# A change to a kernel

A Trainium2 kernel in raw Bass. Each change is traced through the code before it is run; then its result is given, and at the end why.

## The inputs

From the reference program:

~~~python
kernel_name = 'mk_early_fusion_d2_tok_img512_r4_e7622a'
~~~

The reference program's inputs, by name, type and shape:

~~~text
x: float32 [16, 3, 96, 96]
txt: float32 [16, 512, 128]
L0_tok_w: float32 [128, 768]
L0_tok_b: float32 [128]
L0_attn_W1: float32 [128, 640]
L0_attn_b1: float32 [640]
L0_attn_W2: float32 [256, 128]
L0_attn_b2: float32 [128]
L0_attn_gamma: float32 [2, 128]
L0_attn_beta: float32 [2, 128]
L0_attn_norm_scale: float32 []
L0_ffn_W_router: float32 [128, 32]
L0_ffn_b_router: float32 [32]
L0_ffn_W_up: float32 [8, 128, 341]
L0_ffn_b_up: float32 [8, 341]
L0_ffn_W_down: float32 [32, 341, 128]
L0_ffn_b_down: float32 [32, 128]
L1_attn_Wqkv: float32 [384, 128]
L1_attn_gamma: float32 [384]
L1_attn_beta: float32 [384]
L1_attn_Wproj: float32 [128, 128]
L1_attn_bproj: float32 [128]
L1_ffn_ln_scale: float32 [128]
L1_ffn_ln_bias: float32 [128]
L1_ffn_shared_in_w: float32 [512, 128]
L1_ffn_shared_out_w: float32 [128, 256]
L1_ffn_shared_out_b: float32 [128]
L1_ffn_expert_in_w: float32 [512, 128]
L1_ffn_expert_out_weight: float32 [8, 128, 256]
L1_ffn_expert_out_bias: float32 [8, 128]
L1_ffn_group_gate_w: float32 [2, 128]
L1_ffn_expert_gate_w: float32 [8, 128]
L1_ffn_group_bias: float32 [2]
L1_ffn_expert_bias: float32 [8]
~~~

## The kernel

This version passes the check below. Parts that the changes do not touch are left out, as marked.

~~~python
import concourse.bass as bass
from concourse import mybir
from contextlib import ExitStack
import numpy as np
F32 = mybir.dt.float32
BF16 = mybir.dt.bfloat16
I32 = mybir.dt.int32
F32R = mybir.dt.float32r
ALU = mybir.AluOpType
ACT = mybir.ActivationFunctionType
AX = mybir.AxisListType
B = 16
P = 128
TEXT = 512
PATCHES = 36
S = TEXT + PATCHES
NT = B * S
HALF = S // 2
# ... lines 19 to 22 left out
NGRP = 4
SEG = NT // NGRP
SEGP = -(-SEG // 32) * 32
# ... lines 26 to 29 left out
PTILES = 2 * SLOTS // P
# ... lines 31 to 36 left out
ROWW = P + NE
# ... lines 38 to 41 left out
CT = 3
CH = CT * P
TILES = -(-NT // CH) * CT
CHUNKS = TILES // CT
NTP = TILES * P
NEX = 8
BIAS_ROWS = NE + EXPAND // P
COLS = {}
def _columns():
    at = 0
# ... lines 52 to 54 left out
        COLS[name] = (at, n)
# ... lines 56 to 58 left out
MTILES = [(0, 128), (128, 128), (256, ROPE - 256)]
# ... lines 60 to 66 left out
def layernorm(nc, k, H, XN, variants, tag, gain=None):
    sets = NGRP
    with ExitStack() as st:
        sb = lambda n, s, d: st.enter_context(nc.sbuf_tensor(f"{tag}_{n}", s, d))
        ps = lambda n, s: st.enter_context(nc.psum_tensor(f"{tag}_{n}", s, F32))
        nv = len(variants)
        sq = [sb(f"square{g}", [P, S], F32) for g in range(NGRP)]
        rstd = [sb(f"rstd{v}", [P, HALF], F32) for v in range(nv)]
        rstd_parts = [[[sb(f"rstd{v}{part}{i}", [P, HALF], F32R) for part in range(2)] for v in range(nv)] for i in range(2)]
        eps = [sb(f"eps{v}", [P, 1], F32) for v in range(nv)]
        xc_ps = [ps(f"centred{j}", [P, 512]) for j in range(3)]
        var_ps = ps("var", [P, 512])
        bc_ps = [ps(f"bcast{j}", [P, 2, 512]) for j in range(2)]
        centred, evacuated, squared, var_done, std_done, rstd_done, bc_done, scaled, joined, eps_set = (
            k["ln_sems"][n][0] for n in LN_TOTALS)
# ... lines 82 to 85 left out
        block = st.enter_context(nc.Block())
        def tokens(t, i, g, j):
            at = (g * NGRP + i) * S + j * HALF
            return t[:, at:at + HALF]
        def whole(t, i, g):
            at = (g * NGRP + i) * S
            return t[:, at:at + S]
        @block.tensor
        def _(pe):
            def center(i, n):
                c = 8 * i + n
                if c >= 3:
                    pe.wait_ge(evacuated, evacuated0 + c - 2)
                nc.tensor.matmul(xc_ps[c % 3][:, 0:HALF], k["center"][:], tokens(H, i, n // 2, n % 2),
                                 start=True, stop=True).then_inc(centred, 1)
            def variance(i):
                for g in range(NGRP):
                    if g % 2 == 0:
                        pe.wait_ge(squared, squared0 + 2 * i + g // 2 + 1)
                    else:
                        pe.wait_ge(evacuated, evacuated0 + 8 * i + 2 * g + 2)
                    if g == 0 and i > 0:
                        pe.wait_ge(std_done, std0 + nv * i)
                    for j in range(2):
                        last = nc.tensor.matmul(var_ps[32 * g:32 * g + 32, 0:HALF], k["mean_rows"][:, j, :],
                                                sq[g][:, j * HALF:(j + 1) * HALF], start=j == 0, stop=j == 1)
                last.then_inc(var_done, 1)
# ... lines 113 to 121 left out
                        last = nc.tensor.matmul(bc_ps[m % 2][:, j, 0:HALF], k["pick_row_r"][32 * g:32 * g + 32, j, :],
                                                rstd_parts[i % 2][v][part][32 * g:32 * g + 32, :], start=part == 0, stop=part == 1)
# ... lines 124 to 213 left out
        sem = lambda n: nc.alloc_semaphore(f"in_{n}")
# ... lines 215 to 220 left out
        img_in, text_in, const_in, embedded, evacuated, bias_in, cut, laid = (
            sem(n) for n in ("image", "text", "const", "embedded", "evacuated", "bias", "cut", "laid"))
        half = B * PATCHES // 2
        Hb = H[:, 0:NT].rearrange("p (b s) -> p b s", b=B)
        block = st.enter_context(nc.Block())
# ... lines 226 to 246 left out
        def _(act):
            for name, src in consts:
                act.dma_start(k[name][:], x[src]).then_inc(const_in, 16)
            act.wait_ge(const_in, 16 * len(consts))
            at, _ = COLS["tok_b"]
            for j in range(2):
                act.wait_ge(embedded, j + 1)
                nc.scalar.activation(Hb[:, 8 * j:8 * j + 8, 0:PATCHES],
                                     emb[j][:, 0:half].rearrange("p (b s) -> p b s", b=8),
                                     ACT.Identity, bias=k["cols"][:, at:at + 1]).then_inc(evacuated, 1)
        @block.tensor
        def _(pe):
            pe.wait_ge(img_in, 32)
            for j in range(2):
                for t in range(TOK_K):
                    last = nc.tensor.matmul(emb[j][:, 0:half], tok_w[:, t, :], patches[:, t, j * half:(j + 1) * half],
                                            start=t == 0, stop=t == TOK_K - 1)
                last.then_inc(embedded, 1)
# ... lines 265 to 278 left out
            nc.vector.tensor_copy(k["pick_row_r"][:], k["pick_row"][:])
    nc.clear_and_free_semaphores([img_in, text_in, const_in, embedded, evacuated, bias_in, cut, laid])
def gated_attention(nc, k, x, H, HN, moe_d):
    used = []
    with ExitStack() as st:
        sb = lambda n, s, d=F32: st.enter_context(nc.sbuf_tensor(f"ga_{n}", s, d))
        ps = lambda n, s: st.enter_context(nc.psum_tensor(f"ga_{n}", s, F32))
        sem = lambda n: used.append(nc.alloc_semaphore(f"ga_{n}")) or used[-1]
# ... lines 287 to 312 left out
        met, hs_low, qk_low, w_cut = sem("met"), sem("hs_low"), sem("qk_low"), sem("w_cut")
        tail0, tail = MTILES[2]
# ... lines 315 to 323 left out
        block = st.enter_context(nc.Block())
# ... lines 325 to 339 left out
        def _(pe):
# ... lines 341 to 374 left out
            def score(b, p, g, first=False):
                j, mt = divmod(g, 3)
                m0, rows = MTILES[mt]
# ... lines 378 to 441 left out
        def _(act):
# ... lines 443 to 463 left out
            def kernel_of(b, g, first=False):
                j, mt = divmod(g, 3)
                _, rows = MTILES[mt]
# ... lines 467 to 507 left out
        def _(pool):
# ... lines 509 to 522 left out
            def add(b, g, first=False):
                _, rows = MTILES[g % 3]
# ... lines 525 to 558 left out
        def _(dve):
            def rotate(b, g, first=False):
                j, mt = divmod(g, 3)
                _, rows = MTILES[mt]
# ... lines 563 to 566 left out
                xs = scores[g % 2][0:rows, :, 0:HALF]
# ... lines 568 to 573 left out
            def low_of(b, p, n):
                whole, parts = ((q, q_parts[p]), (key, key_parts[p]))[n]
# ... lines 576 to 603 left out
            nc.vector.tensor_tensor(W1p[1][:], W1[:], W1p[0][:], ALU.subtract).then_inc(w_cut, 1)
# ... lines 605 to 610 left out
            with dve.Fori(0, (B - 2) // 2) as i:
                units(2 * i + 1, 1)
                units(2 * i + 2, 0)
            units(B - 1, 1, final=True)
            residual(B - 1)
    nc.clear_and_free_semaphores(used)
def moe_first(nc, k, x, H, moe_d):
# ... lines 618 to 715 stand in the diff
        blk_i = sb("blk_i", [P, 1], I32)
        PAIR = 2 * BLK
        PAIRS = (ROUNDS + 1) // 2
        above = sb("above", [P, SEGP], BF16)
        neg_thr, balance, cut_at = (sb(n, [P, 1]) for n in ("neg_thr", "balance", "cut_at"))
# ... lines 721 to 730 left out
        row = sb("row", [P, 2], I32)
# ... lines 732 to 734 left out
        n_round_f = sb("n_round_f", [1, 1])
        n_round = sb("n_round", [1, 1], I32)
        lst_i = sb("lst_i", [NE, SLOTS], I32)
        lst = sb("lst", [NE, SLOTS])
# ... lines 739 to 746 stand in the diff
        group_row = k["group_row"]
        BITS = 30
        EARLY = 23
        N1 = 2
# ... lines 751 to 753 left out
        ON_ACT = SEGP - ON_DVE
        keys = sb("keys", [P, SEGP])
# ... lines 756 to 761 left out
        trial_set, by_dve, by_act, trial_summed = (sem(n) for n in ("trial_set", "by_dve", "by_act", "trial_summed"))
        thr_known, signed, met_dve = sem("thr_known"), sem("signed"), sem("met_dve")
        block = st.enter_context(nc.Block())
        @block.vector
        def _(dve):
            chain = [0]
            def link(ins):
                chain[0] += 1
                ins.then_inc(step, 1)
                dve.wait_ge(step, chain[0])
            dve.sem_inc(id_free, 1)
# ... lines 773 to 787 stand in the diff
                nc.vector.tensor_scalar(mark[:], PR[:], cand[:].bitcast(F32), None, ALU.is_ge, ALU.add, accum_out=cnt[:]).then_inc(counted, 1)
                dve.wait_ge(summed, i + 1)
                nc.vector.scalar_tensor_tensor(won[:], tot[:, 0:1], float(TOPK), bit[:], ALU.is_ge, ALU.mult).then_inc(step, 1)
                dve.wait_ge(step, at + 2)
                nc.vector.tensor_tensor(found[:], found[:], won[:], ALU.bitwise_or).then_inc(step, 1)
                nc.vector.tensor_single_scalar(bit[:], bit[:], 1, ALU.logical_shift_right).then_inc(step, 1)
                dve.wait_ge(step, at + 4)
            link(nc.vector.tensor_single_scalar(V[:].bitcast(I32), PR[:].bitcast(I32), LOW, ALU.logical_shift_right))
            link(nc.vector.tensor_copy(keys[:], V[:].bitcast(I32)))
            nc.vector.memset(keys[:, SEG:SEGP], -1.0).then_inc(trial_set, 1)
# ... lines 798 to 851 left out
            with dve.Fori(0, steps) as i:
# ... lines 853 to 865 left out
                nc.vector.tensor_tensor(tok[:], tok[:], wanted[:, bass.ds(2 * i, 2), :], ALU.mult).then_inc(step, 1)
                dve.wait_ge(id_free, i + 1)
                dve.wait_ge(step, at + 7)
                nc.vector.tensor_copy(row[:], to_row[:, bass.ds(2 * i, 2)])
                nc.vector.tensor_tensor(ids[:], tok[:], filler[:, bass.ds(2 * i, 2), :], ALU.add).then_inc(step, 1)
                dve.wait_ge(step, at + 8)
                dve.sem_inc(id_ready, 1)
            dve.wait_ge(lists_in, 16)
            nc.vector.tensor_copy(lst[:], lst_i[:]).then_inc(lists_f, 1)
            dve.wait_ge(turned, 1)
            by_pair = idx_ps[:].rearrange("p t (q m) -> p t q m", m=2)
            for o, parts in enumerate((((0, P, 0, 2), (0, 64, 2, 3)), ((64, P, 2, 3), (0, P, 3, PTILES)))):
                for p0, p1, t0, t1 in parts:
                    src = by_pair[p0:p1, t0:t1, :, o]
                    nc.vector.tensor_copy(gather_idx[p0:p1, t0:t1, :], src)
# ... lines 881 to 888 stand in the diff
                    act.wait_ge(trial_summed, i)
# ... lines 890 to 895 stand in the diff
                pe.wait_ge(counted, i + 1)
                nc.tensor.matmul(tot[:, 0:1], k["same_expert"][:], cnt[:], start=True, stop=True).then_inc(summed, 1)
            for i in range(EARLY):
                pe.wait_ge(by_act, i + 1)
# ... lines 900 to 902 left out
            total(0, counted, summed)
            pe.wait_ge(counted, 2)
            nc.tensor.matmul(blk_ps[:], open_[:], k["ident"][:], start=True, stop=True).then_inc(summed, 1)
            pe.wait_ge(left_known, 1)
            left = nc.tensor.value_load(n_left[0:1, 0:1], min_val=1, max_val=BITS - EARLY)
            with pe.Fori(0, left) as i:
                total(i, counted2, summed2)
            pe.wait_ge(counted, N1 + 1)
            nc.tensor.matmul(tot[:, 1:2], k["same_expert"][:], n_gt[:], start=True, stop=True)
            nc.tensor.matmul(tot[:, 2:3], k["earlier_group"][:], n_eq[:], start=True, stop=True).then_inc(summed, 1)
# ... lines 913 to 918 stand in the diff
                    last = nc.tensor.matmul(idx_ps[p0:p0 + n, 2 * o + t, :], lst[:, s0:s0 + n], k["ident"][0:NE, 0:NE], start=True, stop=True)
# ... lines 920 to 926 stand in the diff
                q0 = slice(32 * g, 32 * g + 32)
# ... lines 928 to 933 stand in the diff
            sp.wait_ge(lists_in, 16)
        @block.gpsimd
        def _(pool):
            nc.gpsimd.iota(desc_i[:], pattern=[[1, SEGP]], base=0, channel_multiplier=0).then_inc(desc_done, 1)
            pool.wait_ge(desc_done, 1)
            nc.gpsimd.tensor_scalar(desc[:], desc_i[:], -1.0, group_row[:, 3:4], ALU.mult, ALU.add).then_inc(desc_done, 1)
            pool.wait_ge(rounds_known, 1)
            steps = nc.gpsimd.value_load(n_round[0:1, 0:1], min_val=1, max_val=PAIRS)
            with pool.Fori(0, steps) as i:
                pool.wait_ge(id_ready, i + 1)
                pool.sem_inc(met, 1)
                for p in range(2):
                    nc.gpsimd.indirect_dma_start(out=slots_d, out_offset=bass.IndirectOffsetOnAxis(ap=row[:, p:p + 1], axis=0),
                                                 in_=ids[:, p, :], in_offset=None, bounds_check=NE * BLOCKS - 1,
                                                 oob_is_err=False).then_inc(id_sent, 16)
# ... lines 949 to 951 left out
def run_experts(nc, k, x, gather_idx, scatter_idx, rows_d, y_d):
    with ExitStack() as st:
        sb = lambda n, s, d=F32: st.enter_context(nc.sbuf_tensor(f"ex_{n}", s, d))
        ps = lambda n, s: st.enter_context(nc.psum_tensor(f"ex_ps_{n}", s, F32))
        sem = lambda n: st.enter_context(nc.semaphore(f"ex_s_{n}"))
        PAIRS = NE // 2
        LEAD = 3 * P
        rows = [sb(f"rows{p}", [P, PTILES, ROWW]) for p in range(4)]
# ... lines 960 to 970 left out
        turned, xt_out, up_done, hid_done, y_done, y_out, y_free, met_act = (
            sem(n) for n in ("turned", "xt_out", "up_done", "hid_done", "y_done", "y_out", "y_free", "met_act"))
        sums = y_d.rearrange("c r d -> (c r) d")
        STEP = 4
        block = st.enter_context(nc.Block())
        @block.sync
        def _(sp):
            with sp.Fori(0, PAIRS // STEP) as i:
                for m in range(STEP):
                    q = i * STEP + m
                    if m % 2 == 0:
                        sp.wait_ge(up_done, 6 * (q - 2) + 24)
                        sp.dma_start(up[m // 2][:], x["up"][bass.ds(i * 2 + m // 2, 1), :, :].rearrange("a h f -> h (a f)")).then_inc(up_in[m // 2], 16)
                    for o in range(2):
                        sp.wait_ge(y_done, 2 * q + o + 1)
                        sp.dma_start(down[o][:], x["down"][bass.ds(2 * q + o, 1)].rearrange("a p t d -> p (a t) d")).then_inc(down_in[o], 16)
# ... lines 987 to 1019 left out
                    last = nc.tensor.transpose(xt_ps[o][:, n * P:(n + 1) * P], rows[r][:, t, 0:P], k["ident"][:])
# ... lines 1021 to 1055 left out
        def _(act):
# ... lines 1057 to 1059 left out
            with act.Fori(0, PAIRS // STEP) as i:
                for m in range(STEP):
                    q = i * STEP + m
                    for o in range(2):
# ... lines 1064 to 1071 left out
                        for f, (_, rows_f) in enumerate(FT):
                            act.wait_ge(up_done, 3 * e + f + 1 + 24)
                            bias = k["cols"][0:rows_f, bass.ds(at + (i * 2 + m // 2) * 3 + f, 1)]
# ... lines 1075 to 1077 left out
        def _(dve):
            dve.sem_inc(y_out, 6)
            for q in range(PAIRS):
                for o in range(2):
                    e = 2 * q + o
                    dve.wait_ge(y_done, e + 3)
                    dve.wait_ge(y_free, q + 1)
                    for t, (p0, _, n) in enumerate(PAIR_TILES[o]):
                        at = 2 * o + t
                        prob = rows[q % 4][p0:p0 + n, at, P + e:P + e + 1]
                        nc.vector.tensor_scalar(y[q % 2][p0:p0 + n, at, :], y_ps[o][p0:p0 + n, t, :], prob, None, ALU.mult).then_inc(y_out, 1)
def add_rows(nc, k, H, y_d):
    with ExitStack() as st:
        sem = lambda n: st.enter_context(nc.semaphore(f"ar_{n}"))
        NBUF = 4
        rows = [[st.enter_context(nc.sbuf_tensor(f"ar_rows{p}{q}", [P, 5, P], F32)) for q in range(2)] for p in range(NBUF)]
        out_ps = [st.enter_context(nc.psum_tensor(f"ar_ps{p}", [P, 2, 512], F32)) for p in range(NBUF)]
        turned, summed, joined = sem("turned"), sem("summed"), sem("joined")
        loaded = [sem(f"loaded{p}") for p in range(NBUF)]
        tail = S - 4 * P
        block = st.enter_context(nc.Block())
        @block.sync
        def _(sp):
            sp.sem_inc(turned, NBUF)
            with sp.Fori(0, B // NBUF) as i:
                for p in range(NBUF):
                    c = NBUF * i + p
                    sp.wait_ge(turned, c + 1)
                    for q in range(2):
                        at = c * S
                        sp.dma_start(rows[p][q][:, 0:4, :], y_d[q][bass.ds(at, 4 * P), :].rearrange("(t p) d -> p t d", p=P)).then_inc(loaded[p], 16)
                        sp.dma_start(rows[p][q][0:tail, 4, :], y_d[q][bass.ds(at + 4 * P, tail), :]).then_inc(loaded[p], 16)
        @block.gpsimd
        def _(pool):
            with pool.Fori(0, B // NBUF) as i:
                for p in range(NBUF):
                    pool.wait_ge(loaded[p], 64 * i + 64)
                    for n, t in ((P, slice(0, 4)), (tail, slice(4, 5))):
                        last = nc.gpsimd.tensor_tensor(rows[p][0][0:n, t], rows[p][0][0:n, t], rows[p][1][0:n, t], ALU.add)
                    last.then_inc(joined, 1)
        @block.tensor
        def _(pe):
            pe.sem_inc(summed, NBUF)
            with pe.Fori(0, B // NBUF) as i:
                for p in range(NBUF):
                    c = NBUF * i + p
                    pe.wait_ge(joined, c + 1)
                    pe.wait_ge(summed, c + 1)
                    for t in range(4):
                        nc.tensor.transpose(out_ps[p][:, 0, t * P:(t + 1) * P], rows[p][0][:, t, :], k["ident"][:])
                    nc.tensor.transpose(out_ps[p][:, 1, 0:tail], rows[p][0][0:tail, 4, :], k["ident"][0:tail, 0:tail]).then_inc(turned, 1)
        @block.vector
        def _(dve):
            with dve.Fori(0, B // NBUF) as i:
                for p in range(NBUF):
                    c = NBUF * i + p
                    dve.wait_ge(turned, NBUF + c + 1)
                    for at, n, bank in ((0, 4 * P, 0), (4 * P, tail, 1)):
                        hb = H[:, bass.ds(c * S + at, n)]
                        last = nc.vector.tensor_tensor(hb, hb, out_ps[p][:, bank, 0:n], ALU.add)
                    last.then_inc(summed, 1)
MAGIC = float(1 << 23)
UPWARD = 1.0 + 2.0 ** -23
def spiking_attention(nc, k, x, H):
    with ExitStack() as st:
        sb = lambda n, s, d=F32: st.enter_context(nc.sbuf_tensor(f"sa_{n}", s, d))
        QKV = sb("qkv", [P, 3, NT])
        scale = sb("scale", [P, 3])
        shift = sb("shift", [P, 3])
        with ExitStack() as lnst:
            XN = lnst.enter_context(nc.sbuf_tensor("XN3", [P, NT], F32))
# ... lines 1149 to 1151 left out
def project_qkv(nc, k, x, XN, QKV, scale, shift):
    with ExitStack() as st:
        sb = lambda n, s, d=F32: st.enter_context(nc.sbuf_tensor(f"pq_{n}", s, d))
        sem = lambda n: st.enter_context(nc.semaphore(f"pq_s_{n}"))
# ... lines 1156 to 1160 left out
        eps = sb("eps", [P, 1])
# ... lines 1162 to 1164 left out
        w_in, cut, clipped, spiked, projected, kept, counted, met, stats_done, std_done = (
            sem(n) for n in ("w_in", "cut", "clipped", "spiked", "projected", "kept", "counted", "met", "stats", "std"))
        block = st.enter_context(nc.Block())
        @block.sync
        def _(sp):
            sp.dma_start(w[:], x["wqkv"]).then_inc(w_in, 16)
# ... lines 1171 to 1187 left out
        def _(act):
            act.sem_inc(kept, NQ)
            with act.Fori(0, B // NQ) as i:
                for m in range(NQ):
                    for t in range(3):
                        n = 3 * (NQ * i + m) + t
                        act.wait_ge(projected, n + 2)
                        act.sem_inc(met, 1)
                        nc.scalar.activation(QKV[:, t, bass.ds((NQ * i + m) * S, S)].rearrange("p (a b) -> p a b", a=2),
                                             q_ps[(3 * m + t) % NQ][:, :, 0:HALF], ACT.Copy).then_inc(kept, 1)
            act.wait_ge(stats_done, 1)
            nc.scalar.activation(tmp[:], mv[:, :, 1], ACT.Sqrt, bias=eps[:], scale=1.0).then_inc(std_done, 1)
# ... lines 1200 to 1256 left out
def attend(nc, k, x, H, QKV, scale, shift):
    with ExitStack() as st:
        sb = lambda n, s, d=F32: st.enter_context(nc.sbuf_tensor(f"at_{n}", s, d))
        sem = lambda n: st.enter_context(nc.semaphore(f"at_s_{n}"))
        QA = 256
        QR = S - 2 * QA
        KT = 5
# ... lines 1264 to 1277 left out
        ident = sb("ident", [P, P], BF16)
# ... lines 1279 to 1287 left out
        out_ps = [st.enter_context(nc.psum_tensor(f"at_out{j}", [P, 512], F32)) for j in range(2)]
# ... lines 1289 to 1296 left out
        turned = out_ps[0][:, 0:KT * P // 2].bitcast(BF16)
        block = st.enter_context(nc.Block())
# ... lines 1299 to 1320 left out
        def _(sp):
            sp.dma_start(w, x["wproj"]).then_inc(w_in, 16)
            sp.dma_start(headmask[:], x["headmask"]).then_inc(w_in, 16)
# ... lines 1324 to 1584 left out
            nc.vector.tensor_copy(ident[:], k["ident"][:])
# ... lines 1586 to 1606 left out
        sb = lambda n, s, d=F32: st.enter_context(nc.sbuf_tensor(f"ff_{n}", s, d))
        F = sb("tokens", [P, NTP])
# ... lines 1609 to 1617 left out
def route_tokens(nc, k, x, F, comb, cnt, high, low):
    with ExitStack() as st:
        sb = lambda n, s, d=F32: st.enter_context(nc.sbuf_tensor(f"rt_{n}", s, d))
        sem = lambda n: st.enter_context(nc.semaphore(f"rt_s_{n}"))
# ... lines 1622 to 1625 left out
        GL = sb("logits", [P, TILES, 10])
        s, ns, mx, tot = (sb(n, [P, TILES]) for n in ("second", "first", "max", "total"))
# ... lines 1628 to 1630 left out
        gates_in, scaled, kept, gated, copied, step, shifted, exps, met, loaded, w_high, w_low = (
            sem(n) for n in ("gates_in", "scaled", "kept", "gated", "copied", "step", "shifted", "exps", "met", "loaded",
                             "w_high", "w_low"))
        GLW = CT * 10
        block = st.enter_context(nc.Block())
        @block.sync
        def _(sp):
            sp.dma_start(gates[:], x["gates"]).then_inc(gates_in, 16)
            for name in weights:
                sp.dma_start(weights[name][:], x[name]).then_inc(loaded, 16)
            sp.wait_ge(loaded, 16 * len(weights))
# ... lines 1642 to 1648 left out
        def _(pool):
            for n, name in enumerate(weights):
                pool.wait_ge(w_high, n + 1)
                nc.gpsimd.tensor_tensor(low[name][:], weights[name][:], high[name][:], ALU.subtract).then_inc(w_low, 1)
        @block.scalar
        def _(act):
            def keep(c, p):
                act.wait_ge(gated, c + 1)
                act.sem_inc(met, 1)
                nc.scalar.activation(fb[p][:], F[:, bass.ds(c * CH, CH)], ACT.Copy).then_inc(kept, 1)
            act.wait_ge(scaled, 1)
            loop(act, keep)
            act.wait_ge(shifted, 1)
            nc.scalar.activation(es[:], es[:], ACT.Exp).then_inc(exps, 1)
        @block.tensor
        def _(pe):
            def gate(c, p):
                pe.wait_ge(kept, c + 1)
                pe.wait_ge(copied, c + 1)
                for t in range(CT):
                    last = nc.tensor.matmul(gl_ps[p][:, 10 * t:10 * t + 10], fb[p][:, t * P:(t + 1) * P], gates[:],
                                            start=True, stop=True)
                last.then_inc(gated, 1)
            pe.sem_inc(gated, NB)
            pe.wait_ge(gates_in, 16)
            loop(pe, gate)
        @block.vector
        def _(dve):
# ... lines 1677 to 1680 left out
            def link(ins):
                chain[0] += 1
                ins.then_inc(step, 1)
                dve.wait_ge(step, chain[0])
            wide = lambda a, n: a[:].unsqueeze(2).broadcast_to([P, TILES, n])
# ... lines 1686 to 1733 left out
def mix_experts(nc, k, H, F, comb, cnt, high, low, out):
    with ExitStack() as st:
        sb = lambda n, s, d=F32: st.enter_context(nc.sbuf_tensor(f"mx_{n}", s, d))
        sem = lambda n: st.enter_context(nc.semaphore(f"mx_s_{n}"))
# ... lines 1738 to 1750 left out
        high_done, low_done, f_high, f_low, stored, met = (sem(n) for n in ("high", "low", "f_high", "f_low", "stored", "met"))
# ... lines 1752 to 1755 left out
        block = st.enter_context(nc.Block())
# ... lines 1757 to 1766 left out
        def _(sp):
            with sp.Fori(0, CHUNKS - 1) as c:
                sp.wait_ge(added, 2 * c + 3)
                sp.sem_inc(met, 1)
                sp.dma_start(out[:, bass.ds(c * CH, CH)], H[:, bass.ds(c * CH, CH)]).then_inc(stored, 16)
            sp.wait_ge(added, 2 * (CHUNKS - 1) + 3)
            sp.dma_start(out[:, (CHUNKS - 1) * CH:NT], H[:, (CHUNKS - 1) * CH:NT]).then_inc(stored, 16)
            sp.wait_ge(stored, 16 * CHUNKS)
        @block.tensor
        def _(pe):
# ... lines 1777 to 1789 left out
            def experts(c, p, t):
                if t == 0:
                    pe.wait_ge(low_done, 2 * c + 1)
                tokens = slice(t * P, (t + 1) * P)
# ... lines 1794 to 1804 left out
                    last = nc.tensor.transpose(r_ps[0:NEX + 1, t * P:(t + 1) * P], cnt_b[:, t, :], k["ident"][:])
# ... lines 1806 to 1817 left out
                    last = nc.tensor.transpose(r_ps[:, t * P:(t + 1) * P], R[p][t][:], k["ident"][:])
# ... lines 1819 to 1851 left out
        def _(pool):
            def keep(c):
                pool.wait_ge(cnt_ps, c + 1)
                nc.gpsimd.tensor_copy(cnt_b[:], cnt[:, bass.ds(c * CT, CT), :]).then_inc(cnt_kept, 1)
# ... lines 1856 to 1923 left out
def build(nc, x, out):
    with ExitStack() as ctx:
        sb = lambda n, s, d=F32: ctx.enter_context(nc.sbuf_tensor(n, s, d))
        H = sb("H", [P, NTP])
        k = {"center": sb("center_sb", [P, P]), "mean_rows": sb("mean_rows_sb", [P, 2, 32]), "pick_row": sb("pick_row_sb", [P, 2, P]),
             "pick_row_r": sb("pick_row_r", [P, 2, P], F32R),
             "cols": sb("cols_sb", [P, NCOLS]), "ident": sb("ident_sb", [P, P]), "W1": sb("W1_sb", [P, 5 * P]),
             "W2": sb("W2_sb", [P, 2, P]), "ones_bf": sb("ones_bf", [P, P], BF16), "b1_v3": sb("b1_v3", [P, EXPAND], BF16),
             "down_b3": sb("down_b3", [P, NE * P], BF16),
             "same_expert": sb("same_expert_sb", [P, P]), "earlier_group": sb("earlier_group_sb", [P, P]),
             "router": sb("router_sb", [P, NE]), "group_row": sb("group_row_sb", [P, 4]), "lanes": sb("lanes_sb", [P, BLK])}
        k["ln_sems"] = {n: [ctx.enter_context(nc.semaphore(f"ln_{n}")), 0] for n in LN_TOTALS}
        moe_d = (nc.dram_tensor("token_rows", [NROWS, ROWW], F32, kind="Internal").ap(),
                 nc.dram_tensor("moe_sums", [2, NROWS, P], F32, kind="Internal").ap(),
                 nc.dram_tensor("expert_slots", [NE * BLOCKS, BLK], I32, kind="Internal").ap())
        load_inputs(nc, x, k, H)
        with ExitStack() as st:
            HN = st.enter_context(nc.sbuf_tensor("HN", [P, NT], F32))
            layernorm(nc, k, H, HN, [(1.0, 1e-5), (1.0 + 1e-6, 1e-11)], "ln1",
                      gain=k["cols"][:, COLS["norm"][0]:COLS["norm"][0] + 1])
            gated_attention(nc, k, x, H, HN, moe_d)
        moe_first(nc, k, x, H, moe_d)
        spiking_attention(nc, k, x, H)
        last_ffn(nc, k, x, H, out)
def _arrays(inp):
# ... lines 1949 to 1962 left out
    parts = {
# ... lines 1964 to 1967 left out
        "router_b": np.tile(np.asarray(inp["L0_ffn_b_router"]), NGRP)[:, None],
# ... lines 1969 to 2002 left out
    for t, (m0, rows) in enumerate(MTILES):
# ... lines 2004 to 2018 left out
~~~

## The check

Each version is built for the chip and then run in the instruction-level simulator with its race detector on. The run must end, and the outputs must be finite and agree with the reference within bounds. A version can fail by a data race, a semaphore race, a deadlock, NaN or inf, wrong values, a read of memory that it has not written, or a refusal by the build. The simulator fills memory that was never written with NaN and refuses most reads of bytes that still belong to an earlier tile. The race detector takes semaphore waits and drains, with what follows from them, as order. Queue order serves between TensorE's matmuls and transposes, except in the row-tile case below; on another engine it does not order a compute instruction's write after an earlier compute instruction's read, whatever the distance. It also counts as data races, when nothing orders them, two engines on one PSUM bank and 32-partition quadrant, reads included; two matmuls from different row tiles of one tiling mode into one bank and quadrant; and two Pool instructions in which different Q7 cores both read or both write the same 16 partitions, the cores being counted from each operand's start partition. A wait on an engine's compute instruction covers its earlier compute instructions. Most reads of SBUF or PSUM bytes last written under another tensor's name are refused, padding included.

## Change 1, to the kernel above

~~~diff
--- before.py
+++ after.py
@@ -618,98 +618,222 @@
     rows_d, y_d, slots_d = moe_d
     with ExitStack() as st:
         sb = lambda n, s, d=F32: st.enter_context(nc.sbuf_tensor(n, s, d))
-        L = sb("router_logits", [P, SEGP])
-        with ExitStack() as lnst:
-            XN = lnst.enter_context(nc.sbuf_tensor("XN2", [P, NT], F32))
-            layernorm(nc, k, H, XN, [(1.0, 1e-5)], "ln2")
-            token_rows(nc, k, XN, L, rows_d)
         gather_idx = sb("slot_tokens", [P, PTILES, NE // 2], I32)
         scatter_idx = sb("slot_sums", [P, PTILES, NE // 2], I32)
-        choose_tokens(nc, k, x, L, rows_d, slots_d, gather_idx, scatter_idx)
+        with ExitStack() as chst:
+            XN = chst.enter_context(nc.sbuf_tensor("XN2", [P, NT], F32))
+            T = chst.enter_context(nc.sbuf_tensor("probs_by_token", [P, SEGP], F32))
+            PR = chst.enter_context(nc.sbuf_tensor("probs_by_expert", [P, SEGP], F32))
+            router_norm(nc, k, H, XN, T, PR)
+            choose_tokens(nc, k, x, XN, T, PR, rows_d, slots_d, gather_idx, scatter_idx)
         run_experts(nc, k, x, gather_idx, scatter_idx, rows_d, y_d)
     add_rows(nc, k, H, y_d)
-def token_rows(nc, k, XN, L, rows_d):
+def router_norm(nc, k, H, XN, T, PR):
+    sets = NGRP
+    NB32 = SEGP // 32
+    first_block = [i * S // 32 for i in range(sets)] + [NB32]
     with ExitStack() as st:
-        sb = lambda n, s, d=F32: st.enter_context(nc.sbuf_tensor(f"tr_{n}", s, d))
-        ps = lambda n, s: st.enter_context(nc.psum_tensor(f"tr_ps_{n}", s, F32))
-        sem = lambda n: st.enter_context(nc.semaphore(f"tr_s_{n}"))
-        xs = [sb(f"xs{p}", [P, S]) for p in range(2)]
-        rows = [sb(f"rows{p}", [P, 5, P]) for p in range(2)]
-        logit_ps = ps("logits", [P, 2, 512])
-        row_ps = [ps(f"row{p}", [P, 2, 512]) for p in range(2)]
-        kept, logits, logits_out, turned, copied = (
-            sem(n) for n in ("kept", "logits", "logits_out", "turned", "copied"))
-        stored = [sem(f"stored{p}") for p in range(2)]
-        tail = S - 4 * P
+        sb = lambda n, s, d=F32: st.enter_context(nc.sbuf_tensor(f"ln2_{n}", s, d))
+        ps = lambda n, s: st.enter_context(nc.psum_tensor(f"ln2_{n}", s, F32))
+        sem = lambda n: st.enter_context(nc.semaphore(f"ln2_s_{n}"))
+        L = sb("logits", [P, SEGP])
+        mx, sm, rs = (sb(n, [P, NB32]) for n in ("max", "sum", "rsum"))
+        sq = [sb(f"square{g}", [P, S]) for g in range(NGRP)]
+        rstd = sb("rstd", [P, HALF])
+        rstd_parts = [[sb(f"rstd{part}{i}", [P, HALF], F32R) for part in range(2)] for i in range(2)]
+        eps = sb("eps", [P, 1])
+        xc_ps = [ps(f"centred{j}", [P, 512]) for j in range(2)]
+        var_ps = ps("var", [P, 512])
+        bc_ps = [ps(f"bcast{j}", [P, 2, 512]) for j in range(2)]
+        logits_ps = ps("logits", [P, 512])
+        centred, evacuated, squared, var_done, std_done, rstd_done, bc_done, scaled, eps_set = (
+            sem(n) for n in ("centred", "evacuated", "squared", "var", "std", "rstd", "bc", "scaled", "eps"))
+        logits, logits_out, soft, shifted, exps = (sem(n) for n in ("logits", "logits_out", "soft", "shifted", "exps"))
         block = st.enter_context(nc.Block())
+        def tokens(t, i, g, j):
+            at = (g * NGRP + i) * S + j * HALF
+            return t[:, at:at + HALF]
+        def whole(t, i, g):
+            at = (g * NGRP + i) * S
+            return t[:, at:at + S]
+        def part(t, i):
+            return t[:, 32 * first_block[i]:32 * first_block[i + 1]]
+        @block.tensor
+        def _(pe):
+            def center(i, n):
+                c = 8 * i + n
+                if c >= 2:
+                    pe.wait_ge(evacuated, c - 1)
+                nc.tensor.matmul(xc_ps[c % 2][:, 0:HALF], k["center"][:], tokens(H, i, n // 2, n % 2),
+                                 start=True, stop=True).then_inc(centred, 1)
+            def variance(i):
+                for g in range(NGRP):
+                    if g % 2 == 0:
+                        pe.wait_ge(squared, 2 * i + g // 2 + 1)
+                    else:
+                        pe.wait_ge(evacuated, 8 * i + 2 * g + 2)
+                    if g == 0 and i > 0:
+                        pe.wait_ge(std_done, i)
+                    for j in range(2):
+                        last = nc.tensor.matmul(var_ps[32 * g:32 * g + 32, 0:HALF], k["mean_rows"][:, j, :],
+                                                sq[g][:, j * HALF:(j + 1) * HALF], start=j == 0, stop=j == 1)
+                last.then_inc(var_done, 1)
+            def broadcast(i, g):
+                m = 4 * i + g
+                if g == 0:
+                    pe.wait_ge(rstd_done, 3 * i + 3)
+                if m >= 2:
+                    pe.wait_ge(scaled, m - 1)
+                for j in range(2):
+                    for half in range(2):
+                        last = nc.tensor.matmul(bc_ps[m % 2][:, j, 0:HALF], k["pick_row_r"][32 * g:32 * g + 32, j, :],
+                                                rstd_parts[i % 2][half][32 * g:32 * g + 32, :], start=half == 0, stop=half == 1)
+                last.then_inc(bc_done, 1)
+            def route(i, j):
+                pe.wait_ge(scaled, 4 * i + 4)
+                if i > 0 or j > 0:
+                    pe.wait_ge(logits_out, 2 * i + j)
+                for g in range(NGRP):
+                    last = nc.tensor.matmul(logits_ps[32 * g:32 * g + 32, 0:HALF], k["router"][:], tokens(XN, i, g, j),
+                                            start=True, stop=True)
+                last.then_inc(logits, 1)
+            for n in range(8):
+                center(0, n)
+            variance(0)
+            for t in range(sets):
+                for n in range(8):
+                    if t + 1 < sets:
+                        center(t + 1, n)
+                    if t >= 1 and n % 2 == 1:
+                        broadcast(t - 1, n // 2)
+                    if t >= 2 and n in (4, 6):
+                        route(t - 2, (n - 4) // 2)
+                if t + 1 < sets:
+                    variance(t + 1)
+            broadcast(sets - 1, 0)
+            broadcast(sets - 1, 1)
+            route(sets - 2, 0)
+            broadcast(sets - 1, 2)
+            route(sets - 2, 1)
+            broadcast(sets - 1, 3)
+            route(sets - 1, 0)
+            route(sets - 1, 1)
         @block.scalar
         def _(act):
-            act.sem_inc(logits_out, 1)
-            at, _ = COLS["router_b"]
-            with act.Fori(0, NGRP) as i:
-                for g in range(NGRP):
-                    act.wait_ge(turned, 4 * i + g + 1)
-                    nc.scalar.activation(xs[g % 2][:], XN[:, bass.ds((g * NGRP + i) * S, S)], ACT.Copy).then_inc(kept, 1)
-                act.wait_ge(logits, i + 1)
-                nc.scalar.activation(L[:, bass.ds(i * S, S)].rearrange("p (a b) -> p a b", a=2), logit_ps[:, :, 0:HALF],
+            def keep(i, j):
+                act.wait_ge(logits, 2 * i + j + 1)
+                at, _ = COLS["router_b"]
+                nc.scalar.activation(L[:, i * S + j * HALF:i * S + (j + 1) * HALF], logits_ps[:, 0:HALF],
                                      ACT.Identity, bias=k["cols"][:, at:at + 1]).then_inc(logits_out, 1)
-        @block.tensor
-        def _(pe):
-            pe.sem_inc(turned, 2)
-            with pe.Fori(0, NGRP) as i:
-                for g in range(NGRP):
-                    n = 4 * i + g
-                    if g == 0:
-                        pe.wait_ge(logits_out, i + 1)
-                    pe.wait_ge(kept, n + 1)
-                    for j in range(2):
-                        last = nc.tensor.matmul(logit_ps[32 * g:32 * g + 32, j, 0:HALF], k["router"][:],
-                                                xs[g % 2][:, j * HALF:(j + 1) * HALF], start=True, stop=True)
-                    if g == NGRP - 1:
-                        last.then_inc(logits, 1)
-                    pe.wait_ge(copied, n + 1)
-                    for t in range(4):
-                        nc.tensor.transpose(row_ps[g % 2][:, 0, t * P:(t + 1) * P], xs[g % 2][:, t * P:(t + 1) * P], k["ident"][:])
-                    nc.tensor.transpose(row_ps[g % 2][0:tail, 1, 0:P], xs[g % 2][:, 4 * P:S], k["ident"][:]).then_inc(turned, 1)
+            def exponents(i):
+                act.wait_ge(shifted, i + 1)
+                nc.scalar.activation(part(T, i), part(T, i), ACT.Exp).then_inc(exps, 1)
+            act.wait_ge(eps_set, 2)
+            for i in range(sets):
+                for n in range(8):
+                    g, j = divmod(n, 2)
+                    c = 8 * i + n
+                    act.wait_ge(centred, c + 1)
+                    last = nc.scalar.activation(tokens(XN, i, g, j), xc_ps[c % 2][:, 0:HALF], ACT.Copy)
+                    if g % 2 == 1:
+                        last = nc.scalar.activation(sq[g][:, j * HALF:(j + 1) * HALF], xc_ps[c % 2][:, 0:HALF], ACT.Square)
+                    last.then_inc(evacuated, 1)
+                    if i == 3 and n in (5, 7):
+                        keep(0, (n - 5) // 2)
+                act.wait_ge(var_done, i + 1)
+                if i > 0:
+                    act.wait_ge(rstd_done, 3 * i)
+                nc.scalar.activation(rstd[:], var_ps[:, 0:HALF], ACT.Sqrt, bias=eps[:]).then_inc(std_done, 1)
+            for i in range(1, sets):
+                exponents(i - 1)
+                for j in range(2):
+                    keep(i, j)
+            exponents(sets - 1)
+        @block.gpsimd
+        def _(pool):
+            for i in range(sets):
+                for g in (0, 2):
+                    pool.wait_ge(evacuated, 8 * i + 2 * g + 2)
+                    if i > 0:
+                        pool.wait_ge(var_done, i)
+                    nc.gpsimd.tensor_tensor(sq[g][:], whole(XN, i, g), whole(XN, i, g), ALU.mult).then_inc(squared, 1)
         @block.vector
         def _(dve):
-            dve.sem_inc(copied, 2)
-            nc.vector.memset(L[:, SEG:SEGP], 0.0)
-            with dve.Fori(0, NGRP) as i:
+            chain = [0]
+            def link(ins):
+                chain[0] += 1
+                ins.then_inc(soft, 1)
+                dve.wait_ge(soft, chain[0])
+            def invert(i):
+                dve.wait_ge(std_done, i + 1)
+                nc.vector.reciprocal(rstd[:], rstd[:]).then_inc(rstd_done, 1)
+                dve.wait_ge(rstd_done, 3 * i + 1)
+                part_high, part_low = rstd_parts[i % 2]
+                nc.vector.tensor_copy(part_high[:], rstd[:]).then_inc(rstd_done, 1)
+                dve.wait_ge(rstd_done, 3 * i + 2)
+                nc.vector.tensor_tensor(part_low[:], rstd[:], part_high[:], ALU.subtract).then_inc(rstd_done, 1)
+            def scale(i):
                 for g in range(NGRP):
-                    n = 4 * i + g
-                    dve.wait_ge(turned, n + 3)
-                    dve.wait_ge(stored[g % 2], 32 * (2 * i + g // 2) + 16)
-                    nc.vector.tensor_copy(rows[g % 2][:, 0:4, :], row_ps[g % 2][:, 0, :].rearrange("p (t d) -> p t d", t=4))
-                    nc.vector.tensor_copy(rows[g % 2][0:tail, 4, :], row_ps[g % 2][0:tail, 1, 0:P]).then_inc(copied, 1)
-        @block.sync
-        def _(sp):
-            for p in range(2):
-                sp.sem_inc(stored[p], 16)
-            with sp.Fori(0, NGRP) as i:
-                for g in range(NGRP):
-                    n = 4 * i + g
-                    t0 = (g * NGRP + i) * S
-                    sp.wait_ge(copied, n + 3)
-                    sp.dma_start(rows_d[bass.ds(t0, 4 * P), 0:P].rearrange("(t p) d -> p t d", p=P), rows[g % 2][:, 0:4, :]).then_inc(stored[g % 2], 16)
-                    sp.dma_start(rows_d[bass.ds(t0 + 4 * P, tail), 0:P], rows[g % 2][0:tail, 4, :]).then_inc(stored[g % 2], 16)
-            for p in range(2):
-                sp.wait_ge(stored[p], 16 * B + 16)
-def choose_tokens(nc, k, x, L, rows_d, slots_d, gather_idx, scatter_idx):
+                    m = 4 * i + g
+                    dve.wait_ge(bc_done, m + 1)
+                    if g % 2 == 0:
+                        dve.wait_ge(squared, 2 * i + g // 2 + 1)
+                    nc.vector.tensor_tensor(
+                        whole(XN, i, g).rearrange("p (a b) -> p a b", a=2),
+                        whole(XN, i, g).rearrange("p (a b) -> p a b", a=2),
+                        bc_ps[m % 2][:, :, 0:HALF], ALU.mult).then_inc(scaled, 1)
+            def blocks(i):
+                return part(T, i).rearrange("p (j e) -> p j e", e=32)
+            def wide(a, i):
+                n = first_block[i + 1] - first_block[i]
+                return a[:, first_block[i]:first_block[i + 1]].unsqueeze(2).broadcast_to([P, n, 32])
+            def at(a, i):
+                return a[:, first_block[i]:first_block[i + 1]]
+            def shift(i):
+                dve.wait_ge(logits_out, 2 * i + 2)
+                link(nc.vector.transpose(part(T, i), part(L, i)))
+                link(nc.vector.tensor_reduce(at(mx, i), blocks(i), AX.X, ALU.max))
+                nc.vector.tensor_tensor(blocks(i), blocks(i), wide(mx, i), ALU.subtract).then_inc(shifted, 1)
+            def divide(i):
+                dve.wait_ge(exps, i + 1)
+                link(nc.vector.tensor_reduce(at(sm, i), blocks(i), AX.X, ALU.add))
+                link(nc.vector.reciprocal(at(rs, i), at(sm, i)))
+                link(nc.vector.tensor_tensor(blocks(i), blocks(i), wide(rs, i), ALU.mult))
+                link(nc.vector.transpose(part(PR, i), part(T, i)))
+            nc.vector.memset(L[:, SEG:SEGP], 0.0).then_inc(eps_set, 1)
+            nc.vector.memset(eps[:], 1e-5).then_inc(eps_set, 1)
+            dve.wait_ge(eps_set, 2)
+            invert(0)
+            invert(1)
+            scale(0)
+            invert(2)
+            scale(1)
+            invert(3)
+            shift(0)
+            scale(2)
+            divide(0)
+            shift(1)
+            scale(3)
+            divide(1)
+            shift(2)
+            divide(2)
+            shift(3)
+            divide(3)
+            nc.vector.memset(PR[:, SEG:SEGP], -1.0)
+def choose_tokens(nc, k, x, XN, T, PR, rows_d, slots_d, gather_idx, scatter_idx):
     with ExitStack() as st:
         sb = lambda n, s, d=F32: st.enter_context(nc.sbuf_tensor(f"ct_{n}", s, d))
         ps = lambda n, s: st.enter_context(nc.psum_tensor(f"ct_ps_{n}", s, F32))
         sem = lambda n: st.enter_context(nc.semaphore(f"ct_s_{n}"))
-        NB32 = SEGP // 32
-        T = sb("turned", [P, SEGP])
-        PR = sb("probs", [P, SEGP])
+        GROUPS = [(t, min(4, -(-(NT - t * P) // P))) for t in range(0, TILES, 4)]
+        RB = 3
+        rows = [sb(f"rows{p}", [P, 4, P]) for p in range(RB)]
+        row_ps = [ps(f"row{p}", [P, 512]) for p in range(2)]
+        row_turned, row_kept, row_stored = sem("row_turned"), sem("row_kept"), [sem(f"row_stored{p}") for p in range(RB)]
         V = sb("order", [P, SEGP])
         mark = sb("mark", [P, SEGP], BF16)
         desc_i = sb("desc_i", [P, SEGP], I32)
         desc = sb("desc", [P, SEGP])
-        mx = sb("mx", [P, NB32])
-        sm = sb("sm", [P, NB32])
-        rs = sb("rs", [P, NB32])
         found, bit, cand, won = (sb(n, [P, 1], I32) for n in ("found", "bit", "cand", "won"))
         cnt, n_gt, n_ge, n_eq, take, room, n_blk, first_row = (
             sb(n, [P, 1]) for n in ("cnt", "n_gt", "n_ge", "n_eq", "take", "room", "n_blk", "first_row"))
@@ -739,8 +863,8 @@
         tot = ps("tot", [P, 4])
         blk_ps = ps("blk", [1, P])
         idx_ps = ps("idx", [P, PTILES, NE])
-        (step, exps, counted, summed, probs_out, desc_done, rounds_known, id_ready, id_sent, lists_in, lists_f,
-         turned, extra, met, id_free) = (sem(n) for n in ("step", "exps", "counted", "summed", "probs_out", "desc_done", "rounds_known",
+        (step, counted, summed, probs_out, desc_done, rounds_known, id_ready, id_sent, lists_in, lists_f,
+         turned, extra, met, id_free) = (sem(n) for n in ("step", "counted", "summed", "probs_out", "desc_done", "rounds_known",
                                             "id_ready", "id_sent", "lists_in", "lists_f", "turned", "extra", "met", "id_free"))
         step2, counted2, summed2, left_known = (sem(n) for n in ("step2", "counted2", "summed2", "left_known"))
         T3 = T[:].rearrange("p (j e) -> p j e", e=32)
@@ -773,15 +897,6 @@
             nc.vector.memset(bit[:], 1 << (LOW - 1))
             nc.vector.tensor_scalar(half_expert[:], k["same_expert"][:], -0.5, None, ALU.mult)
             nc.vector.memset(trial[:], float(1 << (EARLY - 1)) - 0.5)
-            link(nc.vector.transpose(T[:], L[:]))
-            link(nc.vector.tensor_reduce(mx[:], T3, AX.X, ALU.max))
-            link(nc.vector.tensor_tensor(T3, T3, mx[:].unsqueeze(2).broadcast_to([P, NB32, 32]), ALU.subtract))
-            dve.wait_ge(exps, 1)
-            link(nc.vector.tensor_reduce(sm[:], T3, AX.X, ALU.add))
-            link(nc.vector.reciprocal(rs[:], sm[:]))
-            link(nc.vector.tensor_tensor(T3, T3, rs[:].unsqueeze(2).broadcast_to([P, NB32, 32]), ALU.mult))
-            link(nc.vector.transpose(PR[:], T[:]))
-            link(nc.vector.memset(PR[:, SEG:SEGP], -1.0))
             def narrow(i, at, step, counted, summed):
                 nc.vector.tensor_tensor(cand[:], found[:], bit[:], ALU.bitwise_or).then_inc(step, 1)
                 dve.wait_ge(step, at + 1)
@@ -881,8 +996,6 @@
                     nc.vector.tensor_scalar_add(scatter_idx[p0:p1, t0:t1, :], src, float(o * NROWS))
         @block.scalar
         def _(act):
-            act.wait_ge(step, 3)
-            nc.scalar.activation(T[:], T[:], ACT.Exp).then_inc(exps, 1)
             for i in range(EARLY):
                 act.wait_ge(trial_set, i + 1)
                 if i > 0:
@@ -890,6 +1003,13 @@
                 nc.scalar.activation(junk[:], keys[:, ON_DVE:SEGP], ACT.Sign, bias=trial[:], scale=-1.0, accum_out=signs[:]).then_inc(by_act, 1)
             act.wait_ge(thr_known, 1)
             nc.scalar.activation(above[:], PR[:], ACT.Sign, bias=neg_thr[:], scale=SCALE, accum_out=balance[:]).then_inc(signed, 1)
+            for n, (t, count) in enumerate(GROUPS):
+                act.wait_ge(row_turned, n + 1)
+                if n >= RB:
+                    act.wait_ge(row_stored[n % RB], 16 * (n // RB))
+                q = min(P, NT - t * P)
+                nc.scalar.activation(rows[n % RB][0:q, 0:count, :], row_ps[n % 2][0:q, 0:count * P].rearrange("p (t d) -> p t d", t=count),
+                                     ACT.Copy).then_inc(row_kept, 1)
         @block.tensor
         def _(pe):
             def total(i, counted, summed):
@@ -913,6 +1033,13 @@
             pe.wait_ge(counted, N1 + 2)
             nc.tensor.matmul(tot[:, 3:4], k["earlier_group"][:], n_blk[:], start=True, stop=True)
             nc.tensor.matmul(blk_ps[:], n_blk[:], k["ident"][:], start=True, stop=True).then_inc(summed, 1)
+            for n, (t, count) in enumerate(GROUPS):
+                if n >= 2:
+                    pe.wait_ge(row_kept, n - 1)
+                for m in range(count):
+                    q = min(P, NT - (t + m) * P)
+                    last = nc.tensor.transpose(row_ps[n % 2][0:q, m * P:(m + 1) * P], XN[:, (t + m) * P:(t + m) * P + q], k["ident"][:])
+                last.then_inc(row_turned, 1)
             pe.wait_ge(lists_f, 1)
             for o, tiles in enumerate(PAIR_TILES):
                 for t, (p0, s0, n) in enumerate(tiles):
@@ -920,7 +1047,6 @@
             last.then_inc(turned, 1)
         @block.sync
         def _(sp):
-            sp.wait_ge(step, 6)
             whole = SEG // 32
             part = SEG - 32 * whole
             for g in range(NGRP):
@@ -928,6 +1054,13 @@
                 sp.dma_start(rows_d[g * SEG:g * SEG + 32 * whole, P:ROWW].rearrange("(j t) e -> t j e", t=32),
                              T3[q0, 0:whole, :]).then_inc(probs_out, 16)
                 sp.dma_start(rows_d[g * SEG + 32 * whole:(g + 1) * SEG, P:ROWW], T3[32 * g:32 * g + part, whole, :]).then_inc(probs_out, 16)
+            for n, (t, count) in enumerate(GROUPS):
+                sp.wait_ge(row_kept, n + 1)
+                q = min(P, NT - t * P)
+                sp.dma_start(rows_d[t * P:t * P + count * q, 0:P].rearrange("(t p) d -> p t d", p=q),
+                             rows[n % RB][0:q, 0:count, :]).then_inc(row_stored[n % RB], 16)
+            for p in range(RB):
+                sp.wait_ge(row_stored[p], 16 * len(GROUPS[p::RB]))
             sp.wait_ge(probs_out, 16 * 2 * NGRP)
             sp.wait_ge(extra, 1)
             sp.dma_start(lst_i[:], slots_d.rearrange("(e b) j -> e (b j)", e=NE)).then_inc(lists_in, 16)
~~~

### Trace

1. Hunks in order.
 - `moe_first`: drops `L`; opens `XN2`, `probs_by_token` (T) and `probs_by_expert` (PR) around `router_norm` and `choose_tokens`.
 - `token_rows` is removed. `router_norm` is new: one block holding a layer norm, router logits, and a softmax in four parts. Its PSUM tensors are `xc_ps` x2, `var_ps`, `bc_ps` x2 and `logits_ps`; its semaphores are all fresh.
 - `choose_tokens`: adds `GROUPS`, `rows` x3, `row_ps` x2 and `row_turned/row_kept/row_stored`; drops mx, sm, rs, `NB32` and `exps`.
 - DVE loses eight softmax links and the PR memset; ACT loses the Exp; SP loses `wait_ge(step, 6)`.
 - ACT, PE and SP gain a loop over `GROUPS`.

2. Space. PSUM in `router_norm` is 2 + 1 + 2x2 + 1 = 8 banks, exactly the eight that exist. `choose_tokens` adds two banks to `tot`, `blk`, `idx`, and possibly a hidden one. In SBUF, XN (35072 bytes) and `rows` (6144) join `choose_tokens`. H is 35328, the constants about 17 KiB, T and PR 17664, and V, mark, desc_i, desc, above and keys about 44 KiB. That is near 155 KiB against roughly 208. The full total cannot be formed from the printed lines, but the margin is large.

3. Names. `sb("logits")` and `ps("logits")` both make `ln2_logits`, one in SBUF and one in PSUM. Would that be refused? The Trainium skill does not say, and no printed line shows a check on it; it stays as a residual risk.

4. Geometry. SEG = 2192, SEGP = 2208, `NB32` = 69, `first_block` = [0, 17, 34, 51, 69]. Parts are columns [0,544), [544,1088), [1088,1632), [1632,2208). Set i writes L columns up to 548(i+1): 548, 1096, 1644, 2192. `shift(i)` waits `logits_out` 2i+2, so every part lies within kept columns. The tail 2192..2207 comes from the L memset, and `dve.wait_ge(eps_set, 2)` covers it. Later `keep` writes start at 548(i+1), past the part being read.

5. PE and ACT, first trips. `center` c=2 waits `evacuated` 1, which means c=0 is evacuated; where g is odd, both `xc_ps` reads precede the increment, which sits on the later instruction. `variance(0)` waits `squared` 1, `evacuated` 4, `squared` 2, `evacuated` 8. `variance(1)` also waits `std_done` 1, so `var_ps` is free. ACT's next squares into `sq[1]`, `sq[3]` come after its own `wait_ge(var_done, i + 1)`; Pool waits `var_done` i. The `rstd` overwrite waits `rstd_done` 3i, the end of the previous invert.

6. Can `rstd_parts[0]` be overwritten by `invert(2)` while `broadcast(0, *)` reads it? DVE runs `scale(0)` first, which waits `bc_done` 4. Likewise `scale(1)` precedes `invert(3)`. Closed.

7. `bc_ps`: m=2 waits `scaled` 1, so m=0 has been consumed. Broadcasts m and m+2 use different row tiles on the same banks, but the chain PE to DVE to PE orders them. `scale` multiplies XN in place: for even g it waits `squared`; for odd g, XN has no Pool reader, and ACT's copy is ordered through `std_done`, `rstd_done` and `bc_done`.

8. Deadlock near t=2. PE order: center(3,4), route(0,0), center(3,5), broadcast(1,2), center(3,6), route(0,1), center(3,7). `route(0,0)` needs `scaled` 4; `scale(0)` follows `invert(1)`, whose `variance(1)` was issued at the end of t=0. `route(0,1)` needs `logits_out` 1; ACT does `keep(0,0)` after n=5, having centred 30 and `logits` 1. center(3,6) (c=30) needs `evacuated` 29, i.e. n=4 of set 3, before that keep. `keep(0,1)` follows n=7, whose center is after `route(0,1)`. No cycle.

9. The tail. DVE `shift(0)` needs `logits_out` 2, available before std 3 ends. At t=3, broadcast(2,2) needs `scaled` 9 from `scale(2)`. `route(1,1)` needs `logits_out` 3: ACT runs `exponents(0)` on `shifted` 1, then `keep(1,0)`. broadcast(3,2) needs `scaled` 13; DVE passes `divide(0)` (exps 1), `shift(1)` (`logits_out` 4), then `scale(3)`. `route(2,1)` needs `logits_out` 5, after `exponents(1)` on `shifted` 2. `route(3,0)` needs `scaled` 16 and `logits_out` 6; `route(3,1)` needs 7. `shift(3)` needs 8, after `exponents(2)` on `shifted` 3. Every wait is fed.

10. Softmax ordering. `link` waits after each transpose, reduce, reciprocal and multiply; the subtract increments `shifted`, ACT exponentiates, and `divide` waits `exps`. The PR tail memset comes after a waited transpose. T and PR are fully written by the four parts, under their own names, and the block's end separates them from `choose_tokens`, just as L's uncounted memset used to cross blocks.

11. Removed links in `choose_tokens`. Memsets of `bit`, `trial` and the `half_expert` product carry no increment; were the removed links their only cover? The next link, `V` from PR, waits `step` after them, and on an in-order engine that covers them. `trial_set` comes later still, so ACT reads `trial` safely. The counts passed as `at` are in omitted lines; `link` counts through `chain[0]`. Further uses of `NB32` or `exps` cannot be seen.

12. Row groups. t = 0, 4, ..., 68: 18 groups, each of count 4 except the last (count 1, q = 64). n=0: PE transposes four tiles into `row_ps[0]`, `row_turned` 1. n=2 waits `row_kept` 1. ACT n=3 waits `row_stored[0]` 16; n=17 waits `row_stored[2]` 80, from n=2,5,8,11,14. SP finally waits 96 each. A buffer's next store is issued only after ACT's wait for the previous one, so no partial counts mix. Last trip: XN[:, 8704:8768] to `row_ps[1][0:64, 0:128]`, stored to rows 8704..8767. XN columns are token order (g·4+i)·548, so the rows match the old stores.

13. Order across engines. PE's group loop follows all totals and precedes `lists_f`; ACT's follows `signed`, which depends on `thr_known` from earlier totals. SP waits `row_kept`, then `probs_out` and `extra`. Nothing that ACT or PE needs there depends on `lists_in`. PE's fp32 transposes are legal; ACT alone reads `row_ps`.

14. Weighing. The riskiest new access is the in-place scaling of XN against Pool's squares, closed by `dve.wait_ge(squared, 2 * i + g // 2 + 1)`. Arithmetic is unchanged in kind, with the same split `rstd`. What remains is the shared name `ln2_logits`, hidden uses of removed names, and space. The forecast is a pass.

Verdict before the run: it passes the check (chance of passing: 77 in 100).

### Result

The version was refused by the build.

~~~text
ValueError: Tensor name 'ln2_logits' already used (TensorDebugInfo(tensor_name='ln2_logits', format='NC', shape=VecI64([128, 2208])))
  line 2078, in build: moe_first(nc, k, x, H, moe_d)
  line 627, in moe_first: router_norm(nc, k, H, XN, T, PR)
  line 648, in router_norm: logits_ps = ps("logits", [P, 512])
  line 637, in <lambda>: ps = lambda n, s: st.enter_context(nc.psum_tensor(f"ln2_{n}", s, F32))
~~~

## Trying a fix

Step 3 of the trace already found this. Both `sb("logits", [P, SEGP])` and `ps("logits", [P, 512])` produce `ln2_logits`; the shape 128 by 2208 is the registered SBUF `L`, and the refusal comes at `logits_ps`. The PSUM tensor needs its own name.

~~~diff
--- before.py
+++ after.py
@@ -646,5 +646,5 @@
         var_ps = ps("var", [P, 512])
         bc_ps = [ps(f"bcast{j}", [P, 2, 512]) for j in range(2)]
-        logits_ps = ps("logits", [P, 512])
+        logits_ps = ps("logits_ps", [P, 512])
         centred, evacuated, squared, var_done, std_done, rstd_done, bc_done, scaled, eps_set = (
             sem(n) for n in ("centred", "evacuated", "squared", "var", "std", "rstd", "bc", "scaled", "eps"))
~~~

The PSUM tensor becomes `ln2_logits_ps`, and no other printed tensor of `router_norm` or `choose_tokens` shares a name. Size, bank count and order stay as they were. The refusal came before most of the change was built, so it may hide a left-out use of `NB32` or `exps`, a space limit or a race. The printed waits on `scaled`, `logits_out`, `rstd_done` and `row_stored` close on recount, so a pass is likely. Chance of passing: 83 in 100.

The patched version failed with a semaphore race.

~~~text
SemaphoreRace: Activation (I-2469) waits for semaphore $118 ln2_s_eps >= 2 but is not ordered after Pool (I-2220) (cleared it to 0), which can make it false again: on hardware the wait may pass before that, after it, or never.
~~~

### A second try, on top of the first

The first fault is gone and one that it hid shows. `ln2_s_eps` holds number 118, which Pool cleared at I-2220 with no order to the wait of ACT at I-2469, `act.wait_ge(eps_set, 2)`. The clear is likely `nc.clear_and_free_semaphores(used)`, which ends `gated_attention` after its block. Before the change, `layernorm` ran next on the lasting `ln_sems`, and its block's end came before `token_rows` took freed numbers. Now `router_norm` takes them at once through `nc.semaphore`, and every engine may run ahead of Pool's clear. A repair must give all fourteen semaphores of `router_norm` numbers that `gated_attention` never held. Allocating them in `build` beside `ln_sems` does so; its block's end then precedes `choose_tokens`. The other printed clear, in `load_inputs`, is already followed by a `layernorm` on `ln_sems`.

~~~diff
--- before.py
+++ after.py
@@ -636,5 +636,5 @@
         sb = lambda n, s, d=F32: st.enter_context(nc.sbuf_tensor(f"ln2_{n}", s, d))
         ps = lambda n, s: st.enter_context(nc.psum_tensor(f"ln2_{n}", s, F32))
-        sem = lambda n: st.enter_context(nc.semaphore(f"ln2_s_{n}"))
+        sem = lambda n: k["ln2_sems"][n]
         L = sb("logits", [P, SEGP])
         mx, sm, rs = (sb(n, [P, NB32]) for n in ("max", "sum", "rsum"))
@@ -2067,4 +2067,7 @@
              "router": sb("router_sb", [P, NE]), "group_row": sb("group_row_sb", [P, 4]), "lanes": sb("lanes_sb", [P, BLK])}
         k["ln_sems"] = {n: [ctx.enter_context(nc.semaphore(f"ln_{n}")), 0] for n in LN_TOTALS}
+        k["ln2_sems"] = {n: ctx.enter_context(nc.semaphore(f"ln2_s_{n}")) for n in (
+            "centred", "evacuated", "squared", "var", "std", "rstd", "bc", "scaled", "eps",
+            "logits", "logits_out", "soft", "shifted", "exps")}
         moe_d = (nc.dram_tensor("token_rows", [NROWS, ROWW], F32, kind="Internal").ap(),
                  nc.dram_tensor("moe_sums", [2, NROWS, P], F32, kind="Internal").ap(),
~~~

The fourteen semaphores are allocated before `load_inputs` and held to the end, so no clear in between touches them, and `router_norm` runs once, so its counts still start at zero. Fourteen more numbers stay taken, and the left-out allocations hide the peak. The semaphores of `choose_tokens` may reuse cleared numbers, but the end of the `router_norm` block lies between. A later data race may still be hidden; a pass is likely. Chance of passing: 82 in 100.

The patched version passed the check.

The pass confirms the separate PSUM name and the semaphores held from `build`. It cures both faults for the check; the patched version was not run on a chip. It gives up fourteen semaphore numbers for the whole program, and no overlap. That `router_norm` "must give all fourteen semaphores" other numbers is too strong: a barrier after the clear would serve as well. No run tested the fourteen one by one. That the clear at I-2220 is the one that ends `gated_attention` is inferred from the printed order of the calls: the message names only Pool and the number 118, and most of the allocations in `gated_attention` are left out.

## Why change 1 failed

SBUF and PSUM tensors share one set of names, as the traceback shows. The removed `token_rows` kept them apart by prefix, `tr_{n}` against `tr_ps_{n}`, and `choose_tokens` does so with `ct_` and `ct_ps_`. The passing `layernorm` shares one prefix, but its printed names differ.

The second rule: the new increments of a reused semaphore have to be ordered after the clear that ended its earlier use, and so does a wait that the old count can meet, or the wait may act on the old count, or lose the new count to the clear and never pass. Until the change, the block of `layernorm` stood between that clear and the next new semaphores.

On a chip. The build refuses this version, so no program exists and nothing reaches a chip.

The trace in hindsight. Step 3 reached the exact pair and left it open as a residual risk because "no printed line shows a check on it"; step 14 then forecast a pass over it. The printed code gave a strong hint: the removed `token_rows` and the kept `choose_tokens` and `run_experts` all put an extra `ps_` in the PSUM prefix. A new helper pair with one prefix and one repeated word was the place to stop.

Step 1 calls the semaphores "all fresh". The names were new, but the number behind `ln2_s_eps` had just been cleared, and the trace asked nowhere what ordered that clear before the first waits. The removal of the `layernorm` call in `moe_first` was the hunk to ask it of.

A smaller slip: step 1 says that DVE loses eight softmax links and the PR memset; the diff removes eight links in all, seven of the softmax and the one around the PR memset. Step 11's conclusion about the memsets stands, on the ground that a wait on an engine's compute instruction covers its earlier compute instructions. Step 4's geometry recounts correctly. The patched version leaves the waits of steps 5 to 13 as they were and passes, which bears out their deadlock and ordering claims as far as the check goes.

To carry over. When a change adds SBUF or PSUM tensors, above all through helpers that share a name prefix, list the full generated names and look for a repeat, since the builder keeps one set of tensor names for both memories. When it adds semaphores, or removes a block between two users of them, also ask whose numbers they reuse and what orders the clear before the first increment and the first wait.
